# A change to a kernel

A Trainium2 kernel in raw Bass. Each change is traced through the code before it is run; then its result is given, and at the end why.

## The inputs

From the reference program:

~~~python
kernel_name = 'mk_flamingo_gated_d2_seqx_r8_1630c6'
~~~

The reference program's inputs, by name, type and shape:

~~~text
x: float32 [32, 64, 512]
ctx_4096: float32 [32, 64, 512]
g_xattn: float32 [2]
g_ffn: float32 [2]
L0_xattn_Wq: float32 [512, 512]
L0_xattn_bq: float32 [512]
L0_xattn_Wk: float32 [512, 128]
L0_xattn_bk: float32 [128]
L0_xattn_Wv: float32 [512, 128]
L0_xattn_bv: float32 [128]
L0_xattn_Wo: float32 [512, 512]
L0_xattn_bo: float32 [512]
L0_ffn_gate_w: float32 [16, 512]
L0_ffn_bias: float32 [16]
L0_ffn_Wg: float32 [16, 256, 512]
L0_ffn_Wu: float32 [16, 256, 512]
L0_ffn_Wd: float32 [16, 512, 256]
L0_ffn_Sg: float32 [256, 512]
L0_ffn_Su: float32 [256, 512]
L0_ffn_Sd: float32 [512, 256]
L1_xattn_conv_w: float32 [1, 2, 7]
L1_xattn_bn_gamma: float32 [1]
L1_xattn_bn_beta: float32 [1]
L1_ffn_Wb: float32 [512, 512]
L1_ffn_bias: float32 [512]
L1_ffn_Wr: float32 [8, 512]
L1_ffn_A: float32 [8, 16, 512]
L1_ffn_Bm: float32 [8, 512, 16]
~~~

## The kernel

This version passes the check below. Parts that the changes do not touch are left out, as marked.

~~~python
from contextlib import ExitStack
import concourse.bass as bass
from concourse import mybir
F32 = mybir.dt.float32
F32R = mybir.dt.float32r
I32 = mybir.dt.int32
ALU = mybir.AluOpType
ACT = mybir.ActivationFunctionType
AX = mybir.AxisListType.X
P = 128
B, S, D = 32, 64, 512
T = B * S
NT = T // P
KD = D // P
NKV, NG, HD = 8, 4, 16
E, I, TOPK = 16, 256, 4
WGU = KD * 2 * I
WALL = WGU + (I // P) * D
NU = T * TOPK // P + E
NSEL = 38
NSUB = S - NSEL
# ... lines 22 to 25 left out
BIG = 3.0e38
C_GATE, C_RB, C_CONV, C_BN, C_BQ, C_BK, C_BV = 0, 4, 20, 34, 36, 40, 41
C_ALL = 42
def holds(n, least):
    return n >= least if isinstance(n, int) else True
def below(n, limit):
    return n < limit if isinstance(n, int) else True
def block_program(nc, io, stop):
    (x_in, ctxT_in, cst_in, wq_in, wkv_in, wo_in, bo_in, gate_in, wall_in,
     wb_in, aw_in, bm_in, b1_in, out) = io
    with ExitStack() as ctx:
        def sb(name, shape, dt=F32, stack=ctx):
            return stack.enter_context(nc.sbuf_tensor(name, shape, dt))
        def sem(name):
            return ctx.enter_context(nc.semaphore(name))
        bank = [ctx.enter_context(nc.psum_tensor(f"bank{i}", [P, 512], F32)) for i in range(8)]
        X = sb("X", [P, NT, D])
        ctxT = sb("ctxT", [P, KD, T])
        cst = sb("cst", [P, C_ALL])
        tg = sb("tg", [P, 4])
        eps = sb("eps", [P, 1])
        ident = sb("ident", [P, P])
        stats = sb("stats", [P, NT, 6])
        mu = sb("mu", [P, NT])
        va = sb("va", [P, NT])
        dm = sb("dm", [P, NT])
        sd = sb("sd", [P, NT])
        rs = sb("rs", [P, NT])
        nb = sb("nb", [P, NT])
        xn = [sb(f"xn{j}", [P, D]) for j in range(2)]
        neg = sb("neg", [P, 8, S])
        best = sb("best", [P, 8, 8])
        band = sb("band", [P, 2, 384])
        with ExitStack() as s1:
            sb("wraw_kept", [P, WALL], F32, s1)
# ... lines 61 to 84 stand in the diff
            sc = sb("sc", [P, NT, 24], F32, sr)
            scr = sb("scr", [P, NT, 24], F32, sr)
            v8 = sb("v8", [P, NT, 8], F32, sr)
            wsum = sb("wsum", [P, NT], F32, sr)
# ... lines 89 to 95 stand in the diff
            ucnt = sb("ucnt", [P, E], I32, sr)
            ushf = sb("ushf", [P, E], I32, sr)
            unum = sb("unum", [P, E], F32, sr)
            uend = sb("uend", [P, E], F32, sr)
            ubase = sb("ubase", [P, E], F32, sr)
            ones16 = sb("ones16", [P, E], F32, sr)
            uiota = sb("uiota", [1, NU], F32, sr)
            ueid = sb("ueid", [1, NU + 1], F32, sr)
            lower = sb("lower", [P, P], F32, sr)
            onesm = sb("onesm", [P, P], F32, sr)
        with ExitStack() as s2:
            wraw = sb("wraw", [P, 2, WALL], F32, s2)
            wh = sb("wh", [P, 3, WALL], F32R, s2)
            wl = sb("wl", [P, 3, WALL], F32R, s2)
            gw = sb("gw", [P, KD, E], F32, s2)
            gwh = sb("gwh", [P, KD, E], F32R, s2)
            gwl = sb("gwl", [P, KD, E], F32R, s2)
            xh = [sb(f"xh{j}", [P, KD, P], F32R, s2) for j in range(2)]
            xl = [sb(f"xl{j}", [P, KD, P], F32R, s2) for j in range(2)]
            sg = [sb(f"sg{j}", [P, I], F32, s2) for j in range(2)]
            zz = [sb(f"zz{j}", [P, I], F32, s2) for j in range(2)]
            zh = [sb(f"zh{j}", [P, 2, P], F32R, s2) for j in range(2)]
            zl = [sb(f"zl{j}", [P, 2, P], F32R, s2) for j in range(2)]
            yo = [sb(f"yo{j}", [P, D], F32, s2) for j in range(2)]
# ... lines 120 to 126 left out
            zero = sb("zero", [P, D], F32, s2)
# ... lines 128 to 133 left out
        with ExitStack() as s3:
# ... lines 135 to 137 left out
            maps = sb("maps", [P, 2, KD, 2, B], F32, s3)
            bsel = sb("bsel", [P, 2], F32, s3)
            tot = sb("tot", [P, KD, B], F32, s3)
            ones3 = sb("ones3", [P, P], F32, s3)
            zc = sb("zc", [P, 2, KD, B], F32, s3)
            zq = sb("zq", [P, 2, KD, B], F32, s3)
# ... lines 144 to 147 left out
            amap = sb("amap", [P, 2, KD, B], F32, s3)
            asel = [sb(f"asel{j}", [P, KD, P], F32, s3) for j in range(2)]
            wb = sb("wb", [P, KD, D], F32, s3)
            aw = sb("aw", [P, KD, 136], F32, s3)
            bm = sb("bm", [P, D], F32, s3)
            b1 = sb("b1", [P, D], F32, s3)
            wbs = [sb(f"wbs{i}", [P, KD, D], F32R, s3) for i in range(2)]
            aws = [sb(f"aws{i}", [P, KD, 136], F32R, s3) for i in range(2)]
            bms = [sb(f"bms{i}", [P, D], F32R, s3) for i in range(2)]
            fh = [sb(f"fh{j}", [P, KD, P], F32R, s3) for j in range(2)]
            fl = [sb(f"fl{j}", [P, KD, P], F32R, s3) for j in range(2)]
            pr = [sb(f"pr{j}", [P, 16], F32, s3) for j in range(2)]
            prr = [sb(f"prr{j}", [P, 16], F32, s3) for j in range(2)]
            m8 = [sb(f"m8{j}", [P, 8], F32, s3) for j in range(2)]
            nm = [sb(f"nm{j}", [P, 8], F32, s3) for j in range(2)]
            lw = [sb(f"lw{j}", [P, LE], F32, s3) for j in range(2)]
            hw = [sb(f"hw{j}", [P, P], F32, s3) for j in range(2)]
            hth = [sb(f"hth{j}", [P, P], F32R, s3) for j in range(2)]
            htl = [sb(f"htl{j}", [P, P], F32R, s3) for j in range(2)]
            fo = [sb(f"fo{j}", [P, D], F32, s3) for j in range(2)]
        xn_d = nc.dram_tensor("xn_d", (T + P, D), F32, kind="Internal").ap()
        acc_d = nc.dram_tensor("acc_d", (T + P, D), F32, kind="Internal").ap()
        tab_d = nc.dram_tensor("tab_d", (NU * P, 2), I32, kind="Internal").ap()
# ... lines 171 to 177 stand in the diff
            rsig rstep rmm tables scat tab0 ids_in pad_in
            g_in0 g_in1 gid aid u_tx u_hi u_lo u_gu u_sg u_z u_zt u_zh u_zl u_y u_yo add_out0 add_out1
            tstep xload nb_ready y3a w4_hi cpre tot_ps tot_sb
            l3 t_done x3_done d3 c3 m3 r3 mstep carried sel_ready utab sum_step bn_step bn_mm bn_act cstep y3p y3 y3t x3_sum
            konst3 w4_split l4 f_tx f_hi f_lo f_h f_base f_step f_exp f_hw f_ht f_hth f_htl f_out f_fin out_d0 out_d1 x4b""".split()
        sm = {n: sem(n) for n in names}
        block = ctx.enter_context(nc.Block())
        def carry(eng):
            eng.sem_inc(sm["carried"], 1)
        def split3(eng, dst, a, b, k_list, first, last):
            n, m = 0, 3 * len(k_list)
            for k in k_list:
                for ia, ib in ((0, 0), (0, 1), (1, 0)):
                    ins = eng.matmul(dst, a[ia](k), b[ib](k), start=(first and n == 0), stop=(last and n == m - 1),
                                     skip_group_check=True)
                    n += 1
            return ins
        @block.sync
        def _(sp):
            sp.dma_start(cst[:], cst_in).then_inc(sm["cst_in"], 16)
            x_v = x_in.rearrange("(t p) d -> p t d", p=P)
            c_v = ctxT_in.rearrange("(k p) n -> p k n", p=P)
            sp.dma_start(wkv[:].rearrange("p k g m -> p k (g m)"), wkv_in.rearrange("(k p) n -> p k n", p=P)).then_inc(sm["wkv_in"], 16)
            sp.dma_start(ctxT[:, :, 0:512], c_v[:, :, 0:512]).then_inc(sm["ctx_in"], 16)
            sp.dma_start(X[:, 0:4, :], x_v[:, 0:4, :]).then_inc(sm["x_in"], 16)
            sp.dma_start(wq[:].rearrange("p k g m -> p k (g m)"), wq_in.rearrange("(k p) n -> p k n", p=P)).then_inc(sm["watt_in"], 16)
# ... lines 204 to 209 left out
            sp.wait_ge(sm["watt_in"], 16)
            sp.dma_start(wo[:], wo_in.rearrange("g p n -> p g n")).then_inc(sm["watt_in"], 16)
            sp.dma_start(bo[:], bo_in).then_inc(sm["watt_in"], 16)
# ... lines 213 to 288 left out
                sp.wait_ge(sm[f"out_d{j}"], 16 * (NT // 2))
        @block.gpsimd
        def _(pool):
            kc = [0]
            def k0(ins):
                kc[0] += 1
                ins.then_inc(sm["konst"], 1)
                pool.wait_ge(sm["konst"], kc[0])
            k0(pool.memset(ident[:], 0.0))
            k0(pool.memset(eps[:], EPS))
            k0(pool.memset(wide[:], 0.0))
            k0(pool.affine_select(wide[:], wide[:], [[-1, 390]], ALU.not_equal, 1.0, base=P + 3, channel_multiplier=1))
            k0(pool.memset(hmask[:], 1.0))
            for j in range(2):
                k0(pool.memset(vblk[j][:], 0.0))
            k0(pool.affine_select(ident[:], ident[:], [[-1, P]], ALU.not_equal, 1.0, base=0, channel_multiplier=1))
            k0(pool.affine_select(hmask[:], hmask[:], [[-HD, NKV]], ALU.is_ge, 0.0, base=0, channel_multiplier=1))
            for j in range(2):
                k0(pool.memset(vblk[j][0:S, :, 32:33], 1.0))
                k0(pool.memset(vblk[j][S:P, :, 33:34], 1.0))
            k0(pool.affine_select(hmask[:], hmask[:], [[HD, NKV]], ALU.is_ge, 0.0, base=HD - 1, channel_multiplier=-1))
# ... lines 310 to 326 stand in the diff
            for b in range(2):
                prepare(b, b)
            add_bias(0)
            with pool.Fori(1, B // 2) as h:
                for j in range(2):
                    prepare(2 * h + j, j)
                add_bias(h)
            if stop == 1:
                return
            pool.wait_ge(sm["x1_done"], NT)
            k0(pool.memset(zero[:], 0.0))
            k0(pool.memset(ids[:], 0))
            k0(pool.iota(ids[:, :, 0], [[0, NU]], base=T, channel_multiplier=1))
            k0(pool.memset(lower[:], 1.0))
            k0(pool.memset(onesm[:], 1.0))
            k0(pool.memset(ones16[:], 1.0))
            k0(pool.iota(tok[:], [[P, NT]], base=0, channel_multiplier=1))
            k0(pool.iota(uiota[:], [[1, NU]], base=0, channel_multiplier=0, allow_small_or_imprecise_dtypes=True))
            k0(pool.memset(sc[:, :, E:24], -BIG))
            k0(pool.affine_select(lower[:], lower[:], [[1, P]], ALU.is_gt, 0.0, base=0, channel_multiplier=-1))
            pool.dma_start(tab_d.rearrange("(p u) o -> p (u o)", p=P), ids[:].rearrange("p u o -> p (u o)"))\
# ... lines 348 to 351 left out
            pool.tensor_tensor(wl[:, 2, :], wraw[:, 0], wh[:, 2, :].bitcast(F32), ALU.subtract).then_inc(sm["s_split"], 1)
# ... lines 353 to 363 left out
            def gather(n, j):
# ... lines 365 to 371 left out
                carry(pool)
                pool.indirect_dma_start(xn[j][:], None, xn_d, bass.IndirectOffsetOnAxis(ap=gidx[j][:, 0:1], axis=0))\
                    .then_inc(sm[f"g_in{j}"], 16)
            def add_results(n, j):
# ... lines 376 to 382 left out
                carry(pool)
# ... lines 384 to 400 left out
            def k3(ins, wait=True):
                kd[0] += 1
                ins.then_inc(sm["konst3"], 1)
# ... lines 404 to 406 left out
            k3(pool.affine_select(bsel[:], bsel[:], [[-S, 2]], ALU.is_ge, 0.0, base=0, channel_multiplier=1))
            k3(pool.affine_select(bsel[:], bsel[:], [[S, 2]], ALU.is_ge, 0.0, base=S - 1, channel_multiplier=-1))
            k3(pool.memset(pr[0][:], -1.0))
            k3(pool.memset(pr[1][:], -1.0))
            def rest(t, j):
# ... lines 412 to 414 left out
                pool.tensor_tensor(sf[j][:], x3T[:, :, bass.ds(t * P, P)], cf[j][:], ALU.subtract).then_inc(sm["d3"], 1)
# ... lines 416 to 420 left out
            for n, (raw, parts) in enumerate(((wb, wbs), (aw, aws), (bm, bms))):
                pool.wait_ge(sm["w4_hi"], n + 1)
                pool.tensor_tensor(parts[1][:], raw[:], parts[0][:].bitcast(F32), ALU.subtract).then_inc(sm["w4_split"], 1)
            k3(pool.tensor_scalar(b1[:], b1[:], tg[:, 3:4], None, ALU.mult))
            def blend(h):
                t = 2 * h
                mk = ctxT[:, :, bass.ds(t * P, P)].rearrange("p k (b c) -> p k b c", c=S)
                av = asel[0][:].rearrange("p k (b c) -> p k b c", c=S)
                if holds(t, 2):
                    pool.wait_ge(sm["y3"], t - 1)
                pool.tensor_tensor(av, mk, amap[:, 1, :, bass.ds(2 * t, 2)].unsqueeze(3).broadcast_to([P, KD, 2, S]),
                                   ALU.mult).then_inc(sm["y3p"], 1)
                pool.wait_ge(sm["y3p"], t + 1)
                pool.tensor_tensor(av, av, amap[:, 0, :, bass.ds(2 * t, 2)].unsqueeze(3).broadcast_to([P, KD, 2, S]),
# ... lines 435 to 441 left out
            def add_bias4(t):
                pool.wait_ge(sm["l4"], t + 1)
                pool.tensor_tensor(X[:, bass.ds(t, 1), :], X[:, bass.ds(t, 1), :], b1[:].unsqueeze(1), ALU.add)\
# ... lines 445 to 448 left out
        def _(act):
# ... lines 450 to 456 left out
            def proj_out(s, r):
                act.wait_ge(sm["proj_done"], 6 * s + r + 1)
                cols = bass.ds(s * 512, 512)
                dst, at, scale = ((KT[:, cols], C_BK, 1.0), (VT[:, cols], C_BV, 1.0))[r] if r < 2 else \
                    (QT[:, r - 2, cols], C_BQ + r - 2, 0.25)
                act.activation(dst, bank[r % 2][:], ACT.Identity, bias=cst[:, at:at + 1], scale=scale)\
                    .then_inc(sm["proj_out"], 1)
            def stage1a(s):
# ... lines 465 to 470 left out
                for i in range(4):
# ... lines 472 to 475 left out
                    act.copy(xnT[:, :, i * P:(i + 1) * P],
# ... lines 477 to 481 left out
                stage1a(s)
            def exps(u, j):
                act.wait_ge(sm["dif_ready"], u + 1)
                if holds(u, 2):
                    act.wait_ge(sm["pt_done"], u - 1)
                act.activation(prob[j][:], dif[j][:].rearrange("p h k -> p (h k)"), ACT.Exp).then_inc(sm["exp_done"], 1)
            def prob_out(u, j):
                act.wait_ge(sm["pt_done"], u + 1)
                if holds(u, 2):
                    act.wait_ge(sm["pv_done"], u - 1)
                act.copy(probT[j][:].rearrange("p a q -> p (a q)"), bank[2 + j][:]).then_inc(sm["ptc_done"], 1)
            def v_out(b, j):
                act.wait_ge(sm["v_done"], b + 1)
                if holds(b, 2):
                    act.wait_ge(sm["pv_done"], 2 * b - 2)
                v = bank[5][:, 0:P].rearrange("p (a h d) -> p a h d", a=4, h=2)
                act.copy(vblk[j][0:S, :, 0:HD], v[0:S, :, 0, :]).then_inc(sm["v_ready"], 1)
                act.copy(vblk[j][S:P, :, HD:2 * HD], v[S:P, :, 1, :]).then_inc(sm["v_ready"], 1)
            def yT_out(u, i):
                act.wait_ge(sm["yt_done"], u + 1)
# ... lines 502 to 508 stand in the diff
                if below(u, 2 * B - 1):
                    exps(u + 1, (i + 1) % 2)
                if below(u, 2 * B):
                    prob_out(u, i % 2)
                if i % 2 == 1 and below(u, 2 * B - 1):
                    v_out((u + 1) // 2, (i + 1) // 2 % 2)
                if holds(u, 2) and below(u, 2 * B + 2):
                    yT_out(u - 2, (i - 2) % 4)
            v_out(0, 0)
            exps(0, 0)
            for i in range(4):
                att_act(i, i)
            with act.Fori(1, NT - 1) as t:
                for i in range(4):
                    att_act(4 * t + i, i)
            for u in range(2 * B - 4, 2 * B + 2):
                att_act(u, u % 4)
            if stop == 1:
                return
            def hi(p, n, j):
# ... lines 529 to 531 left out
                act.copy(xh[j][:].rearrange("p k n -> p (k n)"), bank[j][:]).then_inc(sm[p + "hi"], 1)
# ... lines 533 to 537 left out
            def z_hi(p, n, j):
# ... lines 539 to 541 left out
                act.copy(zh[j][:].rearrange("p k n -> p (k n)"), bank[4][:, 0:I]).then_inc(sm[p + "zh"], 1)
            def logits_out(n, j):
# ... lines 544 to 546 left out
                act.copy(lgT[j][:], bank[4 + j][0:E, 0:P]).then_inc(sm["a_rtc"], 1)
# ... lines 548 to 556 left out
            act.copy(wh[:, 2, :], wraw[:, 0]).then_inc(sm["s_hi"], 1)
# ... lines 558 to 561 left out
            def r_hi(n, j):
# ... lines 563 to 565 left out
                act.copy(xh[j][:].rearrange("p k n -> p (k n)"), bank[j][:]).then_inc(sm["r_hi"], 1)
# ... lines 567 to 577 left out
            def hi_parts(f):
                act.wait_ge(sm["wraw_in"], 16 * f + 32)
                for half in range(2):
                    cols = slice(half * WALL // 2, (half + 1) * WALL // 2)
                    act.copy(wh[:, bass.ds(f % 3, 1), cols].rearrange("p a n -> p (a n)"),
# ... lines 583 to 636 left out
            def x3_out(t, j):
                act.wait_ge(sm["t_done"], t + 1)
                act.copy(x3T[:, :, bass.ds(t * P, P)], bank[j][:].rearrange("p (k n) -> p k n", k=KD))\
                    .then_inc(sm["x3_done"], 1)
                act.wait_ge(sm["tot_ps"], t + 1)
                act.copy(tot[:, :, bass.ds(2 * t, 2)], bank[6 + j][:, 0:8].rearrange("p (k b) -> p k b", k=KD))\
# ... lines 643 to 657 left out
            for raw, parts in ((wb, wbs), (aw, aws), (bm, bms)):
                act.copy(parts[0][:], raw[:]).then_inc(sm["w4_hi"], 1)
# ... lines 660 to 663 left out
            def blend_odd(h):
# ... lines 665 to 667 left out
                for k in range(KD):
                    for b in range(2):
                        ins = act.activation(asel[1][:, k, b * S:(b + 1) * S],
                                             ctxT[:, k, bass.ds(t * P + b * S, S)], ACT.Identity,
                                             bias=amap[:, 0, k, bass.ds(2 * t + b, 1)],
                                             scale=amap[:, 1, k, bass.ds(2 * t + b, 1)])
                ins.then_inc(sm["y3a"], 1)
# ... lines 675 to 681 left out
            def f_hi(n, j):
# ... lines 683 to 685 left out
                act.copy(fh[j][:].rearrange("p k n -> p (k n)"), bank[j][:]).then_inc(sm["f_hi"], 1)
# ... lines 687 to 690 left out
            def f_hth(n, j):
# ... lines 692 to 694 left out
                act.copy(hth[j][:], bank[6][:, 0:P]).then_inc(sm["f_hth"], 1)
# ... lines 696 to 711 left out
        def _(dve):
# ... lines 713 to 715 left out
            def ln_scale(lo, n, tiles, count):
# ... lines 717 to 719 left out
                for n_, ins in enumerate((
                        lambda: dve.tensor_tensor(mu[:, at], m_e, m_o, ALU.add),
                        lambda: dve.tensor_scalar(mu[:, at], mu[:, at], 0.5, None, ALU.mult),
                        lambda: dve.tensor_tensor(dm[:, at], m_e, m_o, ALU.subtract),
                        lambda: dve.tensor_tensor(dm[:, at], dm[:, at], dm[:, at], ALU.mult),
                        lambda: dve.tensor_tensor(va[:, at], v_e, v_o, ALU.add),
                        lambda: dve.tensor_scalar(va[:, at], va[:, at], 1.0 / D, None, ALU.mult),
                        lambda: dve.scalar_tensor_tensor(va[:, at], dm[:, at], 0.25, va[:, at], ALU.mult, ALU.add))):
                    ins().then_inc(sm["lnvar"], 1)
# ... lines 729 to 732 left out
            def ln_apply(t, j, done):
                return dve.tensor_scalar(xn[j][:], X[:, bass.ds(t, 1), :].rearrange("p a d -> p (a d)"),
                                         mu[:, bass.ds(t, 1)],
                                         rs[:, bass.ds(t, 1)], ALU.subtract, ALU.mult).then_inc(sm[done], 1)
            cc = [0]
            def c(ins):
                cc[0] += 1
                ins.then_inc(sm["cstep"], 1)
# ... lines 741 to 751 left out
            dve.tensor_scalar(cst[:, C_BQ:C_BQ + NG], cst[:, C_BQ:C_BQ + NG], 0.25, None, ALU.mult).then_inc(sm["sum_step"], 1)
# ... lines 753 to 762 left out
            def choose(g, k, blk, rnd):
# ... lines 764 to 766 left out
                src = src.rearrange("p (b c) -> p b c", c=S)
                if rnd == 0:
# ... lines 769 to 772 left out
                    carry(dve)
                for b in range(8):
                    ins = dve.max(best[:, b, :], neg[:, b, :])
                ins.then_inc(sm["tstep"], 1)
                dve.wait_ge(sm["tstep"], c0 + 1)
                if rnd < 3:
                    carry(dve)
                if rnd == 3:
# ... lines 781 to 783 left out
                    carry(dve)
                for b in range(8):
                    ins = dve.match_replace(neg[:, b, :], best[:, b, :], neg[:, b, :], -BIG)
                ins.then_inc(sm["tstep"], 1)
                dve.wait_ge(sm["tstep"], c0 + 2)
                if rnd < 3:
                    carry(dve)
# ... lines 791 to 793 left out
            with dve.Fori(1, 4) as s:
                stage1a(s)
                dve.wait_ge(sm["proj_done"], 6 * s)
                for rnd in range(4):
                    choose(s - 1, 0, s - 1, rnd)
            def shift(u, j):
                dve.wait_ge(sm["s_ready"], u + 1)
                sc_v = bank[j][:].rearrange("p (h k) -> p h k", h=NKV)
                dve.tensor_reduce(mx[j][:], sc_v, AX, ALU.max).then_inc(sm["mx_ready"], 1)
                dve.wait_ge(sm["mx_ready"], u + 1)
                if holds(u, 2):
                    dve.wait_ge(sm["exp_done"], u - 1)
                dve.tensor_tensor(dif[j][:], sc_v, mx[j][:].unsqueeze(2).broadcast_to([P, NKV, S]), ALU.subtract)\
                    .then_inc(sm["dif_ready"], 1)
            def normalise(u, j):
                dve.wait_ge(sm["pv_done"], u + 1)
                o = bank[6][:, 0:136].rearrange("p (a n) -> p a n", a=4)
                dve.reciprocal(rec[j][:], o[:, :, 32:34]).then_inc(sm["rec_ready"], 1)
                dve.wait_ge(sm["rec_ready"], u + 1)
                if holds(u, 2):
                    dve.wait_ge(sm["yt_done"], u - 1)
# ... lines 815 to 820 stand in the diff
                dve.scalar_tensor_tensor(X[:, bass.ds(t, 1), :].rearrange("p a d -> p (a d)"), bank[4][:], tg[:, 0:1],
                                         X[:, bass.ds(t, 1), :].rearrange("p a d -> p (a d)"), ALU.mult, ALU.add)\
                    .then_inc(sm["x1_done"], 1)
                dve.wait_ge(sm["x1_done"], t + 1)
                ln_stats(t)
            def att_dve(u, i):
                if below(u, 2 * B - 1):
# ... lines 828 to 833 stand in the diff
            shift(0, 0)
            for i in range(4):
                att_dve(i, i)
            with dve.Fori(1, NT - 1) as t:
                for i in range(4):
# ... lines 839 to 847 stand in the diff
                return
            dve.wait_ge(sm["x1_done"], NT)
            ln_scale(0, NT, 2 * NT, 5)
            for n, (o, i) in enumerate(((gwh, gw), (gwl, gw))):
                dve.wait_ge(sm["gw_in"], 16)
                if n == 0:
                    dve.tensor_copy(gwh[:], gw[:]).then_inc(sm["sum_step"], 1)
                    dve.wait_ge(sm["sum_step"], 2)
                else:
                    dve.tensor_tensor(gwl[:], gw[:], gwh[:].bitcast(F32), ALU.subtract).then_inc(sm["sum_step"], 1)
            def x2n(n, j):
                if holds(n, 2):
                    dve.wait_ge(sm["r_tx"], n - 1)
                    dve.wait_ge(sm[f"store_in{j}"], 16 * (n // 2))
                ln_apply(n, j, "n2")
            def lo(p, n, j):
                dve.wait_ge(sm[p + "hi"], n + 1)
                dve.tensor_tensor(xl[j][:].rearrange("p k n -> p (k n)"), bank[j][:],
                                  xh[j][:].rearrange("p k n -> p (k n)").bitcast(F32), ALU.subtract)\
                    .then_inc(sm[p + "lo"], 1)
            def z_lo(p, n, j):
                dve.wait_ge(sm[p + "zh"], n + 1)
                dve.tensor_tensor(zl[j][:].rearrange("p k n -> p (k n)"), bank[4][:, 0:I],
                                  zh[j][:].rearrange("p k n -> p (k n)").bitcast(F32), ALU.subtract)\
# ... lines 872 to 886 left out
            def r_lo(n, j):
                dve.wait_ge(sm["r_hi"], n + 1)
                dve.tensor_tensor(xl[j][:].rearrange("p k n -> p (k n)"), bank[j][:],
                                  xh[j][:].rearrange("p k n -> p (k n)").bitcast(F32), ALU.subtract)\
# ... lines 891 to 899 left out
            for n in range(NT - 2, NT):
                route_dve(n, n % 2)
            rc = [0]
            def r(ins, wait=True):
                rc[0] += 1
                ins.then_inc(sm["rstep"], 1)
                if wait:
                    dve.wait_ge(sm["rstep"], rc[0])
            dve.wait_ge(sm["rsig"], 1)
            dve.wait_ge(sm["konst"], KONST2)
            rb = cst[:, C_RB:C_RB + E].unsqueeze(1).broadcast_to([P, NT, E])
            r(dve.tensor_tensor(sc[:, :, 0:E], sc[:, :, 0:E], rb, ALU.add))
            for t in range(NT):
                r(dve.max(v8[:, t, :], sc[:, t, 0:E]), t == NT - 1)
            r(dve.tensor_reduce(wsum[:], v8[:, :, 0:TOPK], AX, ALU.add))
            r(dve.tensor_scalar(wsum[:], wsum[:], 1e-20, None, ALU.add))
            r(dve.reciprocal(wrec[:], wsum[:]))
            r(dve.tensor_scalar(wrec[:], wrec[:], tg[:, 2:3], None, ALU.mult))
            r(dve.memset(v8[:, :, TOPK:8], -BIG))
            for t in range(NT):
                r(dve.match_replace(scr[:, t, :], v8[:, t, :], sc[:, t, :], BIG), t == NT - 1)
# ... lines 921 to 935 stand in the diff
            r(dve.tensor_tensor_scan(uend[:], ones16[:], unum[:], 0.0, ALU.mult, ALU.add))
            r(dve.tensor_tensor(ubase[:], uend[:], unum[:], ALU.subtract))
            r(dve.tensor_scalar(ubase[:], ubase[:], float(P), 1.0, ALU.mult, ALU.add))
            r(dve.tensor_tensor(slot[:], bank[7][:, 0:NT * E].rearrange("p (t e) -> p t e", e=E),
                                pre[:, :, 0:NT].rearrange("p e t -> p t e"), ALU.add))
            r(dve.tensor_tensor(slot[:], slot[:], ubase[:].unsqueeze(1).broadcast_to([P, NT, E]), ALU.add))
            r(dve.tensor_tensor(slot[:], slot[:], sel[:], ALU.mult))
            for t in range(NT):
                r(dve.max(k8[:, t, :], slot[:, t, :]), t == NT - 1)
            r(dve.tensor_scalar(sidx[:], k8[:, :, 0:TOPK], -1.0, None, ALU.add))
            for k in range(TOPK):
                r(dve.tensor_tensor(eq[:], slot[:], k8[:, :, k:k + 1].broadcast_to([P, NT, E]), ALU.is_equal))
                r(dve.tensor_tensor(eq[:], eq[:], sc[:, :, 0:E], ALU.mult))
                r(dve.tensor_reduce(wk[:, :, k], eq[:], AX, ALU.add))
            r(dve.tensor_tensor(wk[:], wk[:], wrec[:].unsqueeze(2).broadcast_to([P, NT, TOPK]), ALU.mult))
            r(dve.tensor_scalar(tix[:], sidx[:], P - 1, None, ALU.bitwise_and))
            r(dve.tensor_scalar(tiy[:], sidx[:], 7, None, ALU.arith_shift_right))
            r(dve.scalar_tensor_tensor(tix[:], tix[:], float(NU), tiy[:], ALU.mult, ALU.add))
            r(dve.tensor_copy(tw[:, :, :, 0], tok[:].unsqueeze(2).broadcast_to([P, NT, TOPK])))
            r(dve.tensor_copy(tw[:, :, :, 1].bitcast(F32), wk[:]))
            dve.sem_inc(sm["tables"], 1)
            def lo_parts(f):
                for half in range(2):
# ... lines 959 to 961 left out
                    ins = dve.tensor_tensor(wl[:, three, cols].rearrange("p a n -> p (a n)"),
                                            wraw[:, two, cols].rearrange("p a n -> p (a n)"),
                                            wh[:, three, cols].rearrange("p a n -> p (a n)").bitcast(F32), ALU.subtract)
                ins.then_inc(sm["w_split"], 1)
            def unit_tables():
                r(dve.tensor_tensor(ule[:], uend[0:1, :].unsqueeze(1).broadcast_to([1, NU, E]),
                                    uiota[:].unsqueeze(2).broadcast_to([1, NU, E]), ALU.is_le))
# ... lines 969 to 1039 left out
            def features_rest(t, j):
                dve.wait_ge(sm["d3"], t + 1)
                dve.tensor_reduce(maps[:, 0, :, 1, bass.ds(2 * t, 2)], sf[j][:].rearrange("p k (b c) -> p k b c", c=S),
                                  AX, ALU.max).then_inc(sm["m3"], 1)
            def features(t, j):
# ... lines 1045 to 1051 left out
                cv = cf[j][:].rearrange("p k (b c) -> p k b c", c=S)
# ... lines 1053 to 1068 left out
            c(dve.tensor_tensor(maps[:, 1, :, 1, :], tot[:], maps[:, 1, :, 0, :], ALU.subtract))
# ... lines 1070 to 1072 left out
            def b_(ins):
                bc[0] += 1
                ins.then_inc(sm["bn_step"], 1)
                dve.wait_ge(sm["bn_step"], bc[0])
            dve.wait_ge(sm["bn_mm"], 1)
            b_(dve.tensor_copy(zc[:], bank[4][:, 0:2 * KD * B].rearrange("p (k r b) -> p r k b", k=KD, r=2)))
            b_(dve.tensor_reduce(part[:], zc[:].rearrange("p r k b -> p r (k b)"), AX, ALU.add))
            dve.wait_ge(sm["bn_mm"], 2)
            b_(dve.tensor_scalar(mean[:], bank[5][:, 0:2], 1.0 / (B * D), None, ALU.mult))
            for rr in range(2):
                b_(dve.tensor_scalar(zc[:, rr], zc[:, rr], mean[:, rr:rr + 1], None, ALU.subtract))
# ... lines 1084 to 1086 left out
            b_(dve.tensor_scalar(var[:], bank[5][:, 0:2], 1.0 / (B * D), None, ALU.mult))
# ... lines 1088 to 1094 left out
            b_(dve.tensor_tensor(amap[:, 1], amap[:, 1], amap[:, 0], ALU.subtract))
# ... lines 1096 to 1128 left out
            def f_lo(n, j):
                dve.wait_ge(sm["f_hi"], n + 1)
                dve.tensor_tensor(fl[j][:].rearrange("p k n -> p (k n)"), bank[j][:],
                                  fh[j][:].rearrange("p k n -> p (k n)").bitcast(F32), ALU.subtract)\
                    .then_inc(sm["f_lo"], 1)
            def f_route(n, j):
                dve.wait_ge(sm["f_h"], n + 1)
                carry(dve)
                hb = bank[4 + j]
                step = [0]
                def q(ins):
                    step[0] += 1
                    ins.then_inc(sm["f_step"], 1)
                    dve.wait_ge(sm["f_step"], NF * n + step[0])
                    if step[0] in (4, 8):
                        carry(dve)
# ... lines 1145 to 1159 left out
                dve.tensor_tensor(hw[j][:].rearrange("p (e r) -> p e r", e=LE), hb[:, 0:P].rearrange("p (e r) -> p e r", e=LE),
                                  lw[j][:].unsqueeze(2).broadcast_to([P, LE, LR]), ALU.mult).then_inc(sm["f_hw"], 1)
            def f_htl(n, j):
                dve.wait_ge(sm["f_hth"], n + 1)
                dve.tensor_tensor(htl[j][:], bank[6][:, 0:P], hth[j][:].bitcast(F32), ALU.subtract).then_inc(sm["f_htl"], 1)
# ... lines 1165 to 1194 left out
        def _(pe):
            pe.wait_ge(sm["konst"], KONST1)
            def turn(dst, src, wait_sem, count):
                for k in range(KD):
                    ins = pe.transpose(dst[:, k * P:(k + 1) * P], src[:, k * P:(k + 1) * P], ident[:])
                ins.then_inc(sm[wait_sem], 1)
            def proj(s, r):
                if r >= 2 or holds(s, 1):
                    pe.wait_ge(sm["proj_out"], 6 * s + r - 1)
                for k in range(KD):
                    w = wkv[:, k, r, :] if r < 2 else wq[:, k, r - 2, :]
                    x = ctxT[:, k, bass.ds(s * 512, 512)] if r < 2 else xnT[:, k, :]
                    ins = pe.matmul(bank[r % 2][:], w, x, start=(k == 0), stop=(k == KD - 1))
                ins.then_inc(sm["proj_done"], 1)
            def stage1a(s):
                pe.wait_ge(sm["ctx_in"], 16 * s + 16)
                for r in range(2):
                    proj(s, r)
                for i in range(4):
                    t = 4 * s + i
                    pe.wait_ge(sm["xn_ready"], t + 1)
                    if holds(t, 2):
                        pe.wait_ge(sm["xnT_ready"], t - 1)
                    turn(bank[2 + i % 2], xn[i % 2], "tx_done", t)
                pe.wait_ge(sm["xnT_ready"], 4 * s + 4)
                if not holds(s, 1):
                    pe.wait_ge(sm["watt_in"], 16)
                for r in range(2, 6):
                    proj(s, r)
            pe.wait_ge(sm["wkv_in"], 16)
            stage1a(0)
# ... lines 1226 to 1240 stand in the diff
                    pe.wait_ge(sm["ptc_done"], u - 1)
                turn(bank[2 + j], prob[j], "pt_done", u)
# ... lines 1243 to 1249 stand in the diff
                pe.wait_ge(sm["ptc_done"], u + 1)
                pe.wait_ge(sm["v_ready"], 2 * (u // 2) + 2)
                if holds(u, 1):
                    pe.wait_ge(sm["yn_ready"], u)
                for a in range(4):
                    ins = pe.matmul(bank[6][:, 34 * a:34 * a + 34], probT[j][:, a, :],
                                    vblk[i // 2 % 2][:, a, :], start=True, stop=True)
                ins.then_inc(sm["pv_done"], 1)
# ... lines 1258 to 1273 stand in the diff
                if i == 2 and holds(u, 4):
                    project(t - 1)
                if i % 2 == 1 and below(u, 2 * B - 1):
                    values((u + 1) // 2, (i + 1) // 2 % 2)
                if holds(u, 1) and below(u, 2 * B + 1):
                    weigh(u - 1, (i - 1) % 4)
                if holds(u, 2) and below(u, 2 * B + 2):
                    y_turn(u - 2, i % 2)
                if below(u, 2 * B - 2):
                    scores(u + 2, (i + 2) % 4)
            scores(0, 0)
            scores(1, 1)
            values(0, 0)
            for i in range(4):
                att_pe(i, i, 0)
            with pe.Fori(1, NT - 1) as t:
                for i in range(4):
                    att_pe(4 * t + i, i, t)
            for u in range(2 * B - 4, 2 * B + 2):
                att_pe(u, u % 4, u // 4)
            project(NT - 1)
# ... lines 1295 to 1298 left out
            def gate_up(p, n, j, at):
# ... lines 1300 to 1302 left out
                w = [(lambda k, m=m: m[:, at, k * D:(k + 1) * D]) for m in (wh, wl)]
                split3(pe, bank[2 + j][:], parts(xh[j], xl[j]), w, range(KD), True, True).then_inc(sm[p + "gu"], 1)
            def z_turn(p, n, j):
# ... lines 1306 to 1308 left out
                for k in range(2):
                    ins = pe.transpose(bank[4][:, k * P:(k + 1) * P], zz[j][:, k * P:(k + 1) * P], ident[:])
                ins.then_inc(sm[p + "zt"], 1)
            def down(p, n, j, at, freed):
# ... lines 1313 to 1315 left out
                w = [(lambda k, m=m: m[:, at, WGU + k * D:WGU + (k + 1) * D]) for m in (wh, wl)]
                split3(pe, bank[5 + j][:], parts(zh[j], zl[j]), w, (0, 1), True, True).then_inc(sm[p + "y"], 1)
            def logits(n, j):
# ... lines 1319 to 1321 left out
                split3(pe, bank[4 + j][0:E, 0:P], parts(gwh, gwl), parts(xh[j], xl[j]), range(KD), True, True)\
# ... lines 1323 to 1409 left out
            def x3_turn(t, j):
# ... lines 1411 to 1415 left out
                for k in range(KD):
                    ins = pe.matmul(bank[6 + j][:, 2 * k:2 * k + 2], xn[j][:, k * P:(k + 1) * P], bsel[:], start=True, stop=True)
                ins.then_inc(sm["tot_ps"], 1)
# ... lines 1419 to 1426 left out
            for ko in range(KD):
                terms = [(ch, ki) for ki in range(max(0, ko - 1), min(KD, ko + 2)) for ch in range(2)]
                for n, (ch, ki) in enumerate(terms):
                    off = P + P * (ko - ki)
                    ins = pe.matmul(bank[4][:, ko * 64:(ko + 1) * 64], band[:, ch, off:off + P],
                                    maps[:, ch, ki].rearrange("p r b -> p (r b)"),
                                    start=(n == 0), stop=(n == len(terms) - 1))
            ins.then_inc(sm["bn_mm"], 1)
# ... lines 1435 to 1455 left out
            def f_low(n, j):
# ... lines 1457 to 1459 left out
                split3(pe, bank[4 + j][:, 0:136], parts(fh[j], fl[j]), parts(*aws), range(KD), True, True)\
# ... lines 1461 to 1466 left out
            def f_base(n, j):
                if holds(n, 2):
                    pe.wait_ge(sm["f_out"], n - 1)
                split3(pe, bank[2 + j][:], parts(fh[j], fl[j]), parts(*wbs), range(KD), True, False)\
                    .then_inc(sm["f_base"], 1)
            def f_up(n, j):
                pe.wait_ge(sm["f_htl"], n + 1)
                split3(pe, bank[2 + j][:], (lambda k: hth[j][:], lambda k: htl[j][:]),
# ... lines 1475 to 1495 left out
def kernel(**inputs):
# ... lines 1497 to 1502 left out
    head = a["L0_xattn_bq"].reshape(NKV, NG, HD).transpose(0, 2, 1).reshape(P, NG)
    cols = [head, a["L0_xattn_bk"][:, None], a["L0_xattn_bv"][:, None]]
    cst = np.concatenate([np.broadcast_to(np.concatenate(rows), (P, C_BQ))] + cols, axis=1)
# ... lines 1506 to 1511 left out
    arrays = {
        "x": a["x"].reshape(T, D),
        "ctxT": a["ctx_4096"].reshape(T, D).T,
        "cst": cst,
        "wq": a["L0_xattn_Wq"].reshape(D, NKV, NG, HD).transpose(0, 2, 1, 3).reshape(D, D),
        "wkv": np.concatenate([a["L0_xattn_Wk"], a["L0_xattn_Wv"]], axis=1),
        "wo": a["L0_xattn_Wo"].reshape(NKV, NG, HD, D).transpose(1, 0, 2, 3).reshape(NG, P, D),
        "bo": np.broadcast_to(a["L0_xattn_bo"], (P, D)),
# ... lines 1520 to 1522 left out
        "aw": np.concatenate([a["L1_ffn_A"].reshape(LE * LR, D), a["L1_ffn_Wr"]]).T,
        "bm": a["L1_ffn_Bm"].transpose(0, 2, 1).reshape(LE * LR, D),
        "b1": np.broadcast_to(a["L1_ffn_bias"], (P, D)),
# ... lines 1526 to 1529 left out
    io.append(nc.dram_tensor("out_0", (T, D), F32, kind="ExternalOutput").ap())
    block_program(nc, io, STOP)
    r = run_bass_kernel_spmd(nc, [arrays], core_ids=[0])
    return r.results[0]["out_0"].reshape(B, S, D)
~~~

## The check

Each version is built for the chip and then run in the instruction-level simulator with its race detector on. The run must end, and the outputs must be finite and agree with the reference within bounds. A version can fail by a data race, a semaphore race, a deadlock, NaN or inf, wrong values, a read of memory that it has not written, or a refusal by the build. The simulator fills memory that was never written with NaN and refuses most reads of bytes that still belong to an earlier tile.

## Change 1, to the kernel above

~~~diff
--- before.py
+++ after.py
@@ -61,24 +61,33 @@
             QT = sb("QT", [P, NG, T], F32, s1)
             KT = sb("KT", [P, T], F32, s1)
             VT = sb("VT", [P, T], F32, s1)
-            xnT = sb("xnT", [P, KD, 512], F32, s1)
-            wq = sb("wq", [P, KD, NG, P], F32, s1)
-            wkv = sb("wkv", [P, KD, 2, P], F32, s1)
             wo = sb("wo", [P, NG, D], F32, s1)
+            woh = sb("woh", [P, NG, D], F32R, s1)
+            wol = sb("wol", [P, NG, D], F32R, s1)
             bo = sb("bo", [P, D], F32, s1)
             hmask = sb("hmask", [P, NKV], F32, s1)
             wide = sb("wide", [P, 390], F32, s1)
-            qTb = [sb(f"qTb{j}", [P, NG, S], F32, s1) for j in range(2)]
-            kblk = [sb(f"kblk{j}", [P, NKV, S], F32, s1) for j in range(2)]
+            kh = sb("kh", [P, S], F32R, s1)
+            kl = sb("kl", [P, S], F32R, s1)
+            qbh = [sb(f"qbh{j}", [P, NG, S], F32R, s1) for j in range(2)]
+            qbl = [sb(f"qbl{j}", [P, NG, S], F32R, s1) for j in range(2)]
+            kbl = [sb(f"kbl{j}", [P, NKV, S], F32R, s1) for j in range(2)]
             vTb = [sb(f"vTb{j}", [P, 2, S], F32, s1) for j in range(2)]
             vblk = [sb(f"vblk{j}", [P, 4, 34], F32, s1) for j in range(2)]
             mx = [sb(f"mx{j}", [P, NKV], F32, s1) for j in range(2)]
-            dif = [sb(f"dif{j}", [P, NKV, S], F32, s1) for j in range(2)]
-            prob = [sb(f"prob{j}", [P, NKV * S], F32, s1) for j in range(2)]
-            probT = [sb(f"probT{j}", [P, 4, P], F32, s1) for j in range(2)]
             rec = [sb(f"rec{j}", [P, 4, 2], F32, s1) for j in range(2)]
             yn = [sb(f"yn{j}", [P, 4, 2, HD], F32, s1) for j in range(2)]
-            yT = sb("yT", [P, NG, P], F32, s1)
+            with ExitStack() as s1a:
+                xnT = sb("xnT", [P, KD, 512], F32, s1a)
+                wq = sb("wq", [P, KD, NG, P], F32, s1a)
+                wkv = sb("wkv", [P, KD, 2, P], F32, s1a)
+            with ExitStack() as s1b:
+                kbh = [sb(f"kbh{j}", [P, NKV, S], F32R, s1b) for j in range(2)]
+                dif = [sb(f"dif{j}", [P, NKV, S], F32, s1b) for j in range(2)]
+                prob = [sb(f"prob{j}", [P, NKV * S], F32, s1b) for j in range(2)]
+                probT = [sb(f"probT{j}", [P, 4, P], F32, s1b) for j in range(2)]
+                yTh = sb("yTh", [P, NG, P], F32R, s1b)
+                yTl = sb("yTl", [P, NG, P], F32R, s1b)
         with ExitStack() as sr:
             sb("wraw_kept2", [P, WALL], F32, sr)
             lgT = [sb(f"lgT{j}", [E, P], F32, sr) for j in range(2)]
@@ -89,7 +98,6 @@
             wrec = sb("wrec", [P, NT], F32, sr)
             sel = sb("sel", [P, NT, E], F32, sr)
             pre = sb("pre", [P, E, NT + 1], F32, sr)
-            scan = sb("scan", [P, E * NT], F32, sr)
             slot = sb("slot", [P, NT, E], F32, sr)
             eq = sb("eq", [P, NT, E], F32, sr)
             k8 = sb("k8", [P, NT, 8], F32, sr)
@@ -171,7 +179,7 @@
         names = """cst_in x_in ctx_in watt_in wkv_in gw_in wraw_in w4_in konst gates
             lnstat lnvar lnsd lnrs
             xn_ready tx_done xnT_ready proj_done proj_out
-            b_ready s_ready mx_ready dif_ready exp_done pt_done ptc_done pv_done rec_ready yn_ready
+            b_ready k_step vt_ready wo_split ytl_done s_ready mx_ready dif_ready exp_done pt_done ptc_done pv_done rec_ready yn_ready
             yt_done ytc_done wo_done x1_done v_done v_ready
             s_hi s_split w_split w_hi n2 store_in0 store_in1 load_in0 load_in1 acc_out0 acc_out1 r_tx r_hi r_lo
             a_tx a_hi a_lo a_rt a_rtc lg_t a_gu a_sg a_z a_zt a_zh a_zl a_y a_x
@@ -310,17 +318,33 @@
             pool.wait_ge(sm["gates"], 1)
             pool.wait_ge(sm["watt_in"], 48)
             k0(pool.tensor_scalar(bo[:], bo[:], tg[:, 0:1], None, ALU.mult))
+            pool.tensor_copy(woh[:], wo[:]).then_inc(sm["wo_split"], 1)
+            pool.wait_ge(sm["wo_split"], 1)
+            pool.tensor_tensor(wol[:], wo[:], woh[:].bitcast(F32), ALU.subtract).then_inc(sm["wo_split"], 1)
             pool.wait_ge(sm["proj_out"], 24)
             def prepare(b, j):
                 if holds(b, 2):
                     pool.wait_ge(sm["s_ready"], 2 * b - 2)
                     pool.wait_ge(sm["v_done"], b - 1)
-                pool.tensor_copy(qTb[j][:], QT[:, :, bass.ds(b * S, S)]).then_inc(sm["b_ready"], 1)
-                kv = KT[:, bass.ds(b * S, S)].unsqueeze(1).broadcast_to([P, NKV, S])
-                pool.tensor_tensor(kblk[j][:], kv, hmask[:].unsqueeze(2).broadcast_to([P, NKV, S]),
+                if holds(b, 1):
+                    pool.wait_ge(sm["b_ready"], 4 * b)
+                k, q = KT[:, bass.ds(b * S, S)], QT[:, :, bass.ds(b * S, S)]
+                mask = hmask[:].unsqueeze(2).broadcast_to([P, NKV, S])
+                pool.tensor_copy(kh[:], k).then_inc(sm["k_step"], 1)
+                pool.tensor_copy(qbh[j][:], q).then_inc(sm["b_ready"], 1)
+                pool.wait_ge(sm["k_step"], 2 * b + 1)
+                carry(pool)
+                pool.tensor_tensor(kl[:], k, kh[:].bitcast(F32), ALU.subtract).then_inc(sm["k_step"], 1)
+                pool.tensor_tensor(kbh[j][:], kh[:].bitcast(F32).unsqueeze(1).broadcast_to([P, NKV, S]), mask,
+                                   ALU.mult).then_inc(sm["b_ready"], 1)
+                pool.wait_ge(sm["b_ready"], 4 * b + 1)
+                carry(pool)
+                pool.tensor_tensor(qbl[j][:], q, qbh[j][:].bitcast(F32), ALU.subtract).then_inc(sm["b_ready"], 1)
+                pool.wait_ge(sm["k_step"], 2 * b + 2)
+                pool.tensor_tensor(kbl[j][:], kl[:].bitcast(F32).unsqueeze(1).broadcast_to([P, NKV, S]), mask,
                                    ALU.mult).then_inc(sm["b_ready"], 1)
                 pool.tensor_copy(vTb[j][:], VT[:, bass.ds(b * S, S)].unsqueeze(1).broadcast_to([P, 2, S]))\
-                    .then_inc(sm["b_ready"], 1)
+                    .then_inc(sm["vt_ready"], 1)
             def add_bias(t):
                 pool.tensor_tensor(X[:, bass.ds(t, 1), :], X[:, bass.ds(t, 1), :], bo[:].unsqueeze(1), ALU.add)\
                     .then_inc(sm["x4b"], 1)
@@ -502,7 +526,7 @@
                 if i == 0 and holds(u, 4):
                     act.wait_ge(sm["wo_done"], u // 4)
                 g, b = 2 * (i % 2), i // 2
-                act.copy(yT[:, g:g + 2, b * S:(b + 1) * S],
+                act.copy(yTh[:, g:g + 2, b * S:(b + 1) * S],
                          bank[7][:, 0:P].rearrange("p (g q) -> p g q", g=2))\
                     .then_inc(sm["ytc_done"], 1)
             def att_act(u, i):
@@ -815,6 +839,12 @@
                 dve.tensor_tensor(yn[j][:], o[:, :, 0:32].rearrange("p a (h d) -> p a h d", h=2),
                                   rec[j][:].unsqueeze(3).broadcast_to([P, 4, 2, HD]), ALU.mult)\
                     .then_inc(sm["yn_ready"], 1)
+            def yT_low(u, i):
+                dve.wait_ge(sm["ytc_done"], u + 1)
+                g, b = 2 * (i % 2), i // 2
+                dve.tensor_tensor(yTl[:, g:g + 2, b * S:(b + 1) * S], bank[7][:, 0:P].rearrange("p (g q) -> p g q", g=2),
+                                  yTh[:, g:g + 2, b * S:(b + 1) * S].bitcast(F32), ALU.subtract)\
+                    .then_inc(sm["ytl_done"], 1)
             def residual1(t):
                 dve.wait_ge(sm["wo_done"], t + 1)
                 dve.wait_ge(sm["x4b"], t + 1)
@@ -828,6 +858,8 @@
                     shift(u + 1, (i + 1) % 2)
                 if holds(u, 1) and below(u, 2 * B + 1):
                     normalise(u - 1, (i - 1) % 2)
+                if holds(u, 2) and below(u, 2 * B + 2):
+                    yT_low(u - 2, (i - 2) % 4)
                 if i == 2 and holds(u, 4):
                     residual1((u - 2) // 4 - 1)
             dve.wait_ge(sm["gates"], 1)
@@ -839,9 +871,10 @@
                     if below(t, NT):
                         shift(4 * t + i + 1, (i + 1) % 2)
                         normalise(4 * t + i - 1, (i - 1) % 2)
+                        yT_low(4 * t + i - 2, (i - 2) % 4)
                         if i == 2:
                             residual1(t - 1)
-            for u in range(2 * B - 4, 2 * B + 1):
+            for u in range(2 * B - 4, 2 * B + 2):
                 att_dve(u, u % 4)
             residual1(NT - 1)
             if stop == 1:
@@ -921,15 +954,16 @@
             r(dve.tensor_scalar(sel[:], scr[:, :, 0:E], 1e38, None, ALU.is_gt), False)
             dve.wait_ge(sm["rstep"], rc[0])
             dve.sem_inc(sm["sel_ready"], 1)
+            scan = scr[:].rearrange("p t e -> p (t e)")[:, 0:E * NT]
             r(dve.memset(eq[:], 1.0))
             r(dve.memset(eq[:].rearrange("p t e -> p (t e)")[:, ::NT], 0.0))
             r(dve.memset(pre[:, :, 0], 0.0))
             dve.wait_ge(sm["rmm"], 1)
             r(dve.tensor_copy(slot[:].rearrange("p t e -> p (t e)").rearrange("p (e t) -> p e t", t=NT),
                               bank[7][:, NT * E:2 * NT * E].rearrange("p (t e) -> p e t", e=E)))
-            r(dve.tensor_tensor_scan(scan[:], eq[:].rearrange("p t e -> p (t e)"), slot[:].rearrange("p t e -> p (t e)"),
+            r(dve.tensor_tensor_scan(scan, eq[:].rearrange("p t e -> p (t e)"), slot[:].rearrange("p t e -> p (t e)"),
                                      0.0, ALU.mult, ALU.add))
-            r(dve.tensor_copy(pre[:, :, 1:NT + 1], scan[:].rearrange("p (e t) -> p e t", t=NT)))
+            r(dve.tensor_copy(pre[:, :, 1:NT + 1], scan.rearrange("p (e t) -> p e t", t=NT)))
             r(dve.tensor_scalar(ucnt[:], pre[:, :, NT], float(P - 1), None, ALU.add))
             r(dve.tensor_scalar(ushf[:], ucnt[:], 7, None, ALU.arith_shift_right))
             r(dve.tensor_scalar(unum[:], ushf[:], 1.0, None, ALU.max))
@@ -1226,15 +1260,16 @@
             with pe.Fori(1, 4) as s:
                 stage1a(s)
             pe.wait_ge(sm["proj_out"], 24)
-            pe.wait_ge(sm["watt_in"], 48)
+            pe.wait_ge(sm["wo_split"], 2)
             def scores(u, i):
                 j = i % 2
-                pe.wait_ge(sm["b_ready"], 3 * (u // 2) + 3)
+                pe.wait_ge(sm["b_ready"], 4 * (u // 2) + 4)
                 if holds(u, 2):
                     pe.wait_ge(sm["dif_ready"], u - 1)
                 g, jb = 2 * (i % 2), i // 2 % 2
-                pe.matmul(bank[j][:], qTb[jb][:, g:g + 2, :].rearrange("p g q -> p (g q)"),
-                          kblk[jb][:].rearrange("p h k -> p (h k)"), start=True, stop=True).then_inc(sm["s_ready"], 1)
+                q = [(lambda k, m=m: m[jb][:, g:g + 2, :].rearrange("p g q -> p (g q)")) for m in (qbh, qbl)]
+                kb = [(lambda k, m=m: m[jb][:].rearrange("p h k -> p (h k)")) for m in (kbh, kbl)]
+                split3(pe, bank[j][:], q, kb, (0,), True, True).then_inc(sm["s_ready"], 1)
             def prob_turn(u, j):
                 pe.wait_ge(sm["exp_done"], u + 1)
                 if holds(u, 2):
@@ -1243,7 +1278,7 @@
             def values(b, j):
                 if holds(b, 1):
                     pe.wait_ge(sm["v_ready"], 2 * b)
-                pe.wait_ge(sm["b_ready"], 3 * b + 3)
+                pe.wait_ge(sm["vt_ready"], b + 1)
                 pe.transpose(bank[5][:, 0:P], vTb[j][:].rearrange("p a k -> p (a k)"), ident[:]).then_inc(sm["v_done"], 1)
             def weigh(u, i):
                 j = i % 2
@@ -1258,16 +1293,16 @@
             def y_turn(u, j):
                 pe.wait_ge(sm["yn_ready"], u + 1)
                 if holds(u, 1):
-                    pe.wait_ge(sm["ytc_done"], u)
+                    pe.wait_ge(sm["ytl_done"], u)
                 pe.transpose(bank[7][:, 0:P], yn[j][:].rearrange("p a h d -> p (a h d)"), ident[:])\
                     .then_inc(sm["yt_done"], 1)
             def project(t):
-                pe.wait_ge(sm["ytc_done"], 4 * t + 4)
+                pe.wait_ge(sm["ytl_done"], 4 * t + 4)
                 if holds(t, 1):
                     pe.wait_ge(sm["x1_done"], t)
-                for g in range(NG):
-                    ins = pe.matmul(bank[4][:], yT[:, g, :], wo[:, g, :], start=(g == 0), stop=(g == NG - 1))
-                ins.then_inc(sm["wo_done"], 1)
+                y = [(lambda g, m=m: m[:, g, :]) for m in (yTh, yTl)]
+                w = [(lambda g, m=m: m[:, g, :]) for m in (woh, wol)]
+                split3(pe, bank[4][:], y, w, range(NG), True, True).then_inc(sm["wo_done"], 1)
             def att_pe(u, i, t):
                 if below(u, 2 * B):
                     prob_turn(u, i % 2)
~~~

### Trace

1. The diff, hunk by hunk.
- Allocation in `s1`: adds F32R `woh`, `wol`, `kh`, `kl`, `qbh`, `qbl`, `kbl`; drops `qTb`, `kblk`, `yT`. `xnT`, `wq`, `wkv` move to `s1a`. `kbh`, `dif`, `prob`, `probT`, `yTh`, `yTl` go to `s1b`, opened after `s1a` closes.
- `sr`: drops `scan`.
- Semaphores: adds `k_step`, `vt_ready`, `wo_split`, `ytl_done`.
- Pool: splits `wo`; `prepare` splits K and Q; `b_ready` 4 per b, `k_step` 2 per b, `vt_ready` 1 per b.
- ACT `yT_out`: writes `yTh` from `bank[7]`.
- DVE: new `yT_low` reads `bank[7]` and `yTh`, writes `yTl`; called in `att_dve`, the loop and the tail (now to `2 * B + 2`).
- DVE routing: `scan` becomes a view of `scr`.
- PE: `scores` and `project` use `split3`; waits change to `wo_split`, `b_ready`, `vt_ready`, `ytl_done`.

2. Space. NT = 16, T = 2048, WALL = 2048 + 1024 = 3072. Bytes per partition in `s1` plus the larger substack:
- Before: wraw_kept 12288, QT 32768, KT 8192, VT 8192, xnT 8192, wq 8192, wkv 4096, wo 8192, bo 2048, hmask 32, wide 1560, qTb 2048, kblk 4096, vTb 1024, vblk 1088, mx 64, dif, prob, probT 12288, rec 64, yn 1024, yT 2048: 117496.
- After, in `s1`: 12288 + 32768 + 16384 + 24576 (wo, woh, wol) + 2048 + 32 + 1560 + 512 + 4096 + 4096 + 1024 + 1088 + 64 + 64 + 1024 = 101624. `s1a` is 20480; `s1b` is 4096 + 12288 + 4096 = 20480. Peak 122104.
- `s2` holds wraw 24576, wh and wl 73728, gw 768, xh and xl 8192, sg and zz 4096, zh and zl 4096, yo 4096, zero 2048 = 121600, plus lines left out. The new peak is at most 504 bytes above what already fits. With the permanent tensors (about 80 KiB) the total is near 200 KiB, under the roughly 208 KiB that the Trainium skill, SBUF — State Buffer, gives as usable.

3. Aliasing of `s1a` and `s1b`. Can a `s1b` write meet a `s1a` read? The last readers are the matmuls of `proj(3, 5)`. `proj_out` 24 follows `proj_done` 24, and the Trainium skill, PSUM — Partial Sum Buffer, states that matmuls complete in program order. Pool writes `kbh` after `pool.wait_ge(sm["proj_out"], 24)`. `dif` follows `s_ready`, `prob` follows `dif_ready`, `probT` follows `pt_done`, `yTh` follows `yt_done`; `s_ready`, `pt_done` and `yt_done` come from PE after its own `proj_out` 24 wait, and `dif_ready` comes from DVE behind `s_ready`. The `wq` and `wkv` loads finish before the matmuls that read them. Each `s1b` tensor is written under its name before it is read.

4. The `wo` split. The copy follows `watt_in` 48; `pool.wait_ge(sm["wo_split"], 1)` orders the subtract; PE's `wo_split` 2 replaces `watt_in` 48 and implies it. PE no longer reads `wo`.

5. `prepare`, read-after-write. For b = 0: `kh` gives `k_step` 1, the wait is `2 * b + 1` = 1; `kl` gives 2, and the wait before `kbl` is 2. For b = 31 the waits are 63 and 64. The next write of `kh` sits behind `b_ready` 4b, the full count of the previous call, which covers `kbh` and `kbl`; `kbl` itself followed `k_step` 2b, so the read of `kh` by `kl` is covered too. Reuse of slot j: b = 2 waits `s_ready` 2, the scores of u = 0, 1, and `v_done` 1 for `vTb[0]`. These hold.

6. The wait `pool.wait_ge(sm["b_ready"], 4 * b + 1)`. For b = 0 the value is 1. Before it the queue holds two increments of `b_ready`: the `qbh` copy and the `kbh` product. The only wait between them is on `k_step` 1, carried by the `kh` copy, which is issued before the `qbh` copy and says nothing about it. Can `kbh` alone meet the wait while `qbh` is unfinished? Both are Pool instructions. The Trainium skill, GPSIMD Engine Reference, states that each core starts the next instruction once its share of the previous one is done, and that an instruction completes when all eight cores are done; it warns that reads across cores need a wait. Every core therefore finishes its share of `qbh` before its share of `kbh`, so the value 4b + 1 is the `qbh` copy, and the wait on it is the explicit wait for `qbl`. No other engine increments `b_ready`. PE waits only on full counts: 4 for u = 0, 1; 128 for u = 62, 63.

7. `values(b)` waits `vt_ready` b + 1, one producer, one increment per call. `values(0)` needs 1, `values(31)` needs 32.

8. `bank[7]` and `yTh`/`yTl`. For unit u: PE transpose gives `yt_done` u + 1; ACT copies, `ytc_done` u + 1; DVE waits for that value, reads the bank, `ytl_done` u + 1; PE's next transpose waits `ytl_done` u + 1. The three engines take the bank in turn. Index check: u = 2, i = 2 calls `yT_low(0, 0)` with g = 0, b = 0, matching `yT_out(0, 0)`. Overwrite of `yTl` at unit 4: ACT waits `wo_done` 1 at i = 0, DVE follows through `ytc_done` 5; units 5 to 7 come later on the same queues. Counts: prologue units 0, 1; loop t = 1 to 14 units 2 to 57; tail u = 60 to 65 units 58 to 63. `ytl_done` reaches 64, the value `project(15)` needs. At u = 65 `shift` is off (65 is not below 63), `normalise` is off (not below 65), i = 1 skips `residual1`.

9. Deadlock? DVE trip u: `shift(u+1)`, `normalise(u-1)`, `yT_low(u-2)`, at i = 2 `residual1`. PE trip u: `project(t-1)` at i = 2, `weigh(u-1)`, `y_turn(u-2)`, `scores(u+2)`. At u = 6, `project(0)` needs `ytl_done` 4, unit 3, from DVE trip 5; that needs `y_turn(3)` in PE trip 5, which needs `yn_ready` 4 (DVE trip 4) and `ytl_done` 3 (DVE trip 4). ACT trip 5 reaches `yT_out(3)` after `exps(6)` (DVE `shift(6)`, first in trip 5), `prob_out(5)` and `v_out(3)` (early in PE trip 5). In trip 6, `yT_out(4)` needs `wo_done` 1 from `project(0)`, earlier in PE trip 6. `project(1)` at u = 10 needs `x1_done` 1 from DVE trip 6. Every dependency points backward.

10. Operands and values. F32R outputs from Pool, ACT and DVE have the forms of `wl`, `xh`, `xl` and `gwh`, except Pool's `tensor_copy` into F32R, on which the Trainium skill does not say. Pool touches SBUF only. `yT_low` has one PSUM input. The mask is 0 or 1, so `kbh + kbl` is the masked K; `split3` drops only low × low. Each group starts with `start=True` on its own bank, 512 columns wide.

11. `scan` in `scr`: 256 of 384 columns. The printed last reader of `scr` is the `sel` compare, finished at the `rstep` wait before the scan; `scan` is written before `pre` reads it. Dropping `scan` shifts `slot`, `eq` and later `sr` tensors by 1024 bytes; whether their accesses are ordered with those of the `s2` tensors that they overlap is decided partly in lines left out.

12. Weighing. No printed line gives a certain fault. The riskiest new access is the read of `qbh` by the `qbl` subtract, closed by `pool.wait_ge(sm["b_ready"], 4 * b + 1)`; were that wait judged ambiguous, a semaphore race would come first. Next ranks a refusal of Pool's F32R copy, then the shifted `sr` layout. The forecast is a pass.

Verdict before the run: it passes the check (chance of passing: 64 in 100).

### Result

The version passed the check.

## Why change 1 passed

A near version failed with a data race:

~~~text
RaceCondition: Single-core race (core 0)
WRITE(kh) without proper synchronization with prior op READ(kh) which is Pool instruction #26, but this WRITE is only synchronized with Pool instructions through #25.
Prior Instruction I-312 :  PL TensorTensor out=[dt.float32r@kbh0_set:[[512, 128], [1, 512]]] in=[dt.float32@kh_set:[[64, 128], [0, 8], [1, 64]], dt.float32@hmask_set:[[8, 128], [1, 8], [0, 64]]] op=AluOpType.mult  update:S[b_ready]++1
Current Instruction I-319 :  PL TensorCopy out=[dt.float32r@kh_set:[[64, 128], [1, 64]]] in=[dt.float32@KT_set+64:[[2048, 128], [1, 64]]]  update:S[k_step]++1
~~~

From that version to this one:

~~~diff
--- before.py
+++ after.py
@@ -327,4 +327,6 @@
                     pool.wait_ge(sm["s_ready"], 2 * b - 2)
                     pool.wait_ge(sm["v_done"], b - 1)
+                if holds(b, 1):
+                    pool.wait_ge(sm["b_ready"], 4 * b)
                 k, q = KT[:, bass.ds(b * S, S)], QT[:, :, bass.ds(b * S, S)]
                 mask = hmask[:].unsqueeze(2).broadcast_to([P, NKV, S])
~~~

The weak place is `kh`, a single buffer that every `prepare` call rewrites while `kl` and `kbh[j]` read it. In the near version, the last waits before `pool.tensor_copy(kh[:], k)` at b = 1 were `b_ready` 1 (the `qbh` copy) and `k_step` 2 (the `kl` subtract). The `kbh` product is issued after `kl`, so neither wait covers it. The message names that pair: I-319 writes `kh` from `KT_set+64` (b = 1), while I-312, the `kbh0` product, still reads `kh`. The write is synchronized only through #25, likely `kl`, and the read is #26.

This version adds `pool.wait_ge(sm["b_ready"], 4 * b)`. That is the full count of all earlier calls, four increments each, so it includes `kbh`; `kl` is covered by the `k_step` wait.

The rule comes from the message: on Pool, a write after a read of the same bytes needs a wait or an explicit drain between them, and queue order does not count. The Trainium skill, GPSIMD Engine Reference, is narrower: it warns of reading partitions that another core wrote, and here both instructions use the same partitions. Whether the near version would fail on a chip is not run. The earlier kernel had no `kh`; its `kblk` slots were guarded by `s_ready`.

The trace in hindsight. The forecast was right. Step 5 decided it: it tied the next write of `kh` to `b_ready` 4b, the line the near version lacks. Step 12 ranked the `qbh` read as riskiest instead.

Step 2 is somewhat high in "about 80 KiB" and so in "near 200 KiB": the printed permanent tensors total 76476 bytes (74.7 KiB), and with the peak of 122104 that gives 198580 bytes (193.9 KiB). The conclusion stands.

Step 6 inferred completion order from per-core order; step 11 rested on left-out lines. The pass settles, for the build and the simulator only, the `4 * b + 1` wait, Pool's F32R copy and the shifted `sr` layout.

To carry over. When a change adds a single scratch buffer that one Pool loop rewrites each trip, list every reader of it and check that a wait or an explicit drain before the rewrite covers each one, the last-issued reader included.
